# Final normalisation phase: staging buffers for the residual rows, load order, and where the two expert outputs are added to the node features

A Trainium2 kernel in Tile, reviewed for correctness before it was run.

## The reference

~~~python
import numpy as np
import jax
import jax.numpy as jnp
def _softmax(x, axis=-1):
    return jax.nn.softmax(x, axis=axis)
def _gelu(x):
    return jax.nn.gelu(x, approximate=True)
def _silu(x):
    return jax.nn.silu(x)
def _sigmoid(x):
    return jax.nn.sigmoid(x)
def _layernorm(x, axis=-1, eps=1e-05):
    m = jnp.mean(x, axis=axis, keepdims=True)
    v = jnp.var(x, axis=axis, keepdims=True)
    return (x - m) / jnp.sqrt(v + eps)
def _scatter_add(tgt, idx, src, axis=0):
    return tgt.at[idx].add(src)
def _segment_sum(src, seg, n):
    return jax.ops.segment_sum(src, seg, n)
kernel_name = 'mk_gnn_resnorm_d1_gnn_r8_d3ed68'
def setup_inputs(seed: int=0):
    np.random.seed(seed)
    _w = jnp.asarray
    def _rec_inputs():
        import jax
        import jax.numpy as jnp
        _gk = jax.random.key(seed)
        x = -0.0002928 + 1 * jax.random.normal(jax.random.fold_in(_gk, 1), (12500, 256), jnp.float32)
        _s = jax.random.randint(jax.random.fold_in(_gk, 2), (100000,), 0, 12500, jnp.int32)
        _d = jax.random.randint(jax.random.fold_in(_gk, 3), (100000,), 0, 12500, jnp.int32)
        _loop = jnp.arange(12500, dtype=jnp.int32)
        src = jnp.concatenate([_s, _d, _loop])
        dst = jnp.concatenate([_d, _s, _loop])
        _o = jnp.argsort(dst, stable=True)
        src = src[_o]
        dst = dst[_o]
        return (x, src, dst)
    x, src, dst = _rec_inputs()
    def _L0_gnn_setup():
        import jax, jax.numpy as jnp
        import numpy as np
        N_NODES = 2048
        N_EDGES = 32768
        D_IN = 256
        D = 256
        H = 512
        E = 64
        TOP_K = 2
        CAP = 1024
        BN_EPS = 1e-05
        def _moe_ff(x, Wg, bg, w1, b1, w2, b2):
            N = x.shape[0]
            logits = x @ Wg + bg
            vals, idx = jax.lax.top_k(logits, TOP_K)
            gates = jax.nn.softmax(vals, axis=-1)
            e_flat = idx.reshape(-1)
            g_flat = gates.reshape(-1)
            tok = jnp.arange(N * TOP_K) // TOP_K
            order = jnp.argsort(e_flat)
            e_s, tok_s, g_s = (e_flat[order], tok[order], g_flat[order])
            counts = jnp.bincount(e_flat, length=E)
            offs = jnp.concatenate([jnp.zeros((1,), counts.dtype), jnp.cumsum(counts)[:-1]])
            rank = jnp.arange(N * TOP_K) - offs[e_s]
            valid = rank < CAP
            slot = jnp.where(valid, e_s * CAP + rank, E * CAP)
            buf = jnp.zeros((E * CAP + 1, D), x.dtype).at[slot].set(x[tok_s])
            h = buf[:E * CAP].reshape(E, CAP, D)
            h1 = jax.nn.gelu(jnp.einsum('ecd,edh->ech', h, w1) + b1[:, None, :], approximate=False)
            h2 = jnp.einsum('ech,ehd->ecd', h1, w2) + b2[:, None, :]
            out_buf = h2.reshape(E * CAP, D)
            y_s = jnp.where(valid[:, None], out_buf[jnp.minimum(slot, E * CAP - 1)], 0.0)
            return jnp.zeros((N, D), x.dtype).at[tok_s].add(g_s[:, None] * y_s)
        def _forward(feats, W_gc, b_gc, W_res, b_res, Wg, bg, w1, b1, w2, b2, gamma, beta, src, dst):
            n = feats.shape[0]
            ones = jnp.ones((src.shape[0],), feats.dtype)
            deg_out = jnp.clip(jax.ops.segment_sum(ones, src, num_segments=n), 1.0)
            deg_in = jnp.clip(jax.ops.segment_sum(ones, dst, num_segments=n), 1.0)
            h = feats * jax.lax.rsqrt(deg_out)[:, None]
            m = jax.ops.segment_sum(h[src], dst, num_segments=n) * jax.lax.rsqrt(deg_in)[:, None]
            gc = m @ W_gc + b_gc
            x = gc + (feats @ W_res + b_res)
            core = _moe_ff(x, Wg, bg, w1, b1, w2, b2)
            y = x + core
            mean = jnp.mean(y, axis=0)
            var = jnp.mean((y - mean) ** 2, axis=0)
            return (y - mean) * jax.lax.rsqrt(var + BN_EPS) * gamma + beta
        key = jax.random.key(seed)
        ks = jax.random.split(key, 16)
        s = lambda d: 1.0 / np.sqrt(d)
        inp = {'feats': jax.random.normal(ks[0], (N_NODES, D_IN), jnp.float32), 'W_gc': jax.random.normal(ks[1], (D_IN, D), jnp.float32) * s(D_IN), 'b_gc': jnp.zeros((D,), jnp.float32), 'W_res': jax.random.normal(ks[2], (D_IN, D), jnp.float32) * s(D_IN), 'b_res': jnp.zeros((D,), jnp.float32), 'Wg': jax.random.normal(ks[3], (D, E), jnp.float32) * s(D), 'bg': jnp.zeros((E,), jnp.float32), 'w1': jax.random.normal(ks[4], (E, D, H), jnp.float32) * s(D), 'b1': jnp.zeros((E, H), jnp.float32), 'w2': jax.random.normal(ks[5], (E, H, D), jnp.float32) * s(H), 'b2': jnp.zeros((E, D), jnp.float32), 'gamma': jnp.ones((D,), jnp.float32), 'beta': jnp.zeros((D,), jnp.float32), 'src': jax.random.randint(ks[6], (N_EDGES,), 0, N_NODES), 'dst': jax.random.randint(ks[7], (N_EDGES,), 0, N_NODES)}
        return inp
    _L0_gnn_all = _L0_gnn_setup()
    _L0_gnn_in = {k: v for k, v in _L0_gnn_all.items() if k in ('W_gc', 'b_gc', 'W_res', 'b_res', 'Wg', 'bg', 'w1', 'b1', 'w2', 'b2', 'gamma', 'beta')}
    del _L0_gnn_all
    return {'x': x, 'src': src, 'dst': dst, 'L0_gnn_W_gc': _L0_gnn_in['W_gc'], 'L0_gnn_b_gc': _L0_gnn_in['b_gc'], 'L0_gnn_W_res': _L0_gnn_in['W_res'], 'L0_gnn_b_res': _L0_gnn_in['b_res'], 'L0_gnn_Wg': _L0_gnn_in['Wg'], 'L0_gnn_bg': _L0_gnn_in['bg'], 'L0_gnn_w1': _L0_gnn_in['w1'], 'L0_gnn_b1': _L0_gnn_in['b1'], 'L0_gnn_w2': _L0_gnn_in['w2'], 'L0_gnn_b2': _L0_gnn_in['b2'], 'L0_gnn_gamma': _L0_gnn_in['gamma'], 'L0_gnn_beta': _L0_gnn_in['beta']}
def reference(x, src, dst, L0_gnn_W_gc, L0_gnn_b_gc, L0_gnn_W_res, L0_gnn_b_res, L0_gnn_Wg, L0_gnn_bg, L0_gnn_w1, L0_gnn_b1, L0_gnn_w2, L0_gnn_b2, L0_gnn_gamma, L0_gnn_beta):
    import jax
    import jax.numpy as jnp
    def _L0_gnn_ref(feats, W_gc, b_gc, W_res, b_res, Wg, bg, w1, b1, w2, b2, gamma, beta, src, dst):
        import jax, jax.numpy as jnp
        import numpy as np
        N_NODES = 2048
        N_EDGES = 32768
        D_IN = 256
        D = 256
        H = 512
        E = 64
        TOP_K = 2
        CAP = 1024
        BN_EPS = 1e-05
        def _moe_ff(x, Wg, bg, w1, b1, w2, b2):
            N = x.shape[0]
            logits = x @ Wg + bg
            vals, idx = jax.lax.top_k(logits, TOP_K)
            gates = jax.nn.softmax(vals, axis=-1)
            e_flat = idx.reshape(-1)
            g_flat = gates.reshape(-1)
            tok = jnp.arange(N * TOP_K) // TOP_K
            order = jnp.argsort(e_flat)
            e_s, tok_s, g_s = (e_flat[order], tok[order], g_flat[order])
            counts = jnp.bincount(e_flat, length=E)
            offs = jnp.concatenate([jnp.zeros((1,), counts.dtype), jnp.cumsum(counts)[:-1]])
            rank = jnp.arange(N * TOP_K) - offs[e_s]
            valid = rank < CAP
            slot = jnp.where(valid, e_s * CAP + rank, E * CAP)
            buf = jnp.zeros((E * CAP + 1, D), x.dtype).at[slot].set(x[tok_s])
            h = buf[:E * CAP].reshape(E, CAP, D)
            h1 = jax.nn.gelu(jnp.einsum('ecd,edh->ech', h, w1) + b1[:, None, :], approximate=False)
            h2 = jnp.einsum('ech,ehd->ecd', h1, w2) + b2[:, None, :]
            out_buf = h2.reshape(E * CAP, D)
            y_s = jnp.where(valid[:, None], out_buf[jnp.minimum(slot, E * CAP - 1)], 0.0)
            return jnp.zeros((N, D), x.dtype).at[tok_s].add(g_s[:, None] * y_s)
        def _forward(feats, W_gc, b_gc, W_res, b_res, Wg, bg, w1, b1, w2, b2, gamma, beta, src, dst):
            n = feats.shape[0]
            ones = jnp.ones((src.shape[0],), feats.dtype)
            deg_out = jnp.clip(jax.ops.segment_sum(ones, src, num_segments=n), 1.0)
            deg_in = jnp.clip(jax.ops.segment_sum(ones, dst, num_segments=n), 1.0)
            h = feats * jax.lax.rsqrt(deg_out)[:, None]
            m = jax.ops.segment_sum(h[src], dst, num_segments=n) * jax.lax.rsqrt(deg_in)[:, None]
            gc = m @ W_gc + b_gc
            x = gc + (feats @ W_res + b_res)
            core = _moe_ff(x, Wg, bg, w1, b1, w2, b2)
            y = x + core
            mean = jnp.mean(y, axis=0)
            var = jnp.mean((y - mean) ** 2, axis=0)
            return (y - mean) * jax.lax.rsqrt(var + BN_EPS) * gamma + beta
        return _forward(feats, W_gc, b_gc, W_res, b_res, Wg, bg, w1, b1, w2, b2, gamma, beta, src, dst)
    x = _layernorm(x + _L0_gnn_ref(x, L0_gnn_W_gc, L0_gnn_b_gc, L0_gnn_W_res, L0_gnn_b_res, L0_gnn_Wg, L0_gnn_bg, L0_gnn_w1, L0_gnn_b1, L0_gnn_w2, L0_gnn_b2, L0_gnn_gamma, L0_gnn_beta, src, dst), axis=-1)
    return x
_drawn_inputs = setup_inputs
def setup_inputs(seed=0):
    import zlib
    import numpy as np
    out = dict(_drawn_inputs(seed))
    spreads = {'L0_gnn_b_gc': (0.0, 0.1),
     'L0_gnn_b_res': (0.0, 0.1),
     'L0_gnn_bg': (0.0, 0.1),
     'L0_gnn_b1': (0.0, 0.1),
     'L0_gnn_b2': (0.0, 0.1),
     'L0_gnn_gamma': (1.0, 0.2),
     'L0_gnn_beta': (0.0, 0.1)}
    factors = {}
    for name, (base, spread) in spreads.items():
        noise = np.random.default_rng([zlib.crc32(name.encode()), seed]).standard_normal(out[name].shape)
        drawn = base * np.exp(spread * noise) if base else spread * noise
        out[name] = jnp.asarray(drawn.astype(out[name].dtype))
    for name, factor in factors.items():
        out[name] = (out[name] * factor).astype(out[name].dtype)
    return out
~~~

## The kernel before

This version passed the check below.

Parts that the change does not touch are left out, as marked.

~~~python
import heapq
from contextlib import ExitStack
import concourse.bass as bass
import concourse.tile as tile
from concourse import mybir
from concourse._compat import with_exitstack
F32 = mybir.dt.float32
F16 = mybir.dt.float16
BF16 = mybir.dt.bfloat16
I32 = mybir.dt.int32
U32 = mybir.dt.uint32
AF = mybir.ActivationFunctionType
ALU = mybir.AluOpType
AX = mybir.AxisListType
PSUM = bass.MemoryType.PSUM
DRAM = bass.MemoryType.DRAM
P = 128
N = 12500
D = 256
H = 512
E = 64
CAP = 1024
EPS = 1e-5
M = 212500
NT = (N + P - 1) // P
NP = NT * P
RAG = N - (NT - 1) * P
EP = 125
EC = M // EP
G = 25
GA = 8
GD = G - GA
KG = EC // G
CK = 4
SW = 78
SEG = -(-EC // SW)
RK = 8
GR = 12
HG = 34
HC = HG * GR
HE = HC * P
L = 1624
NL = -(-(M - HE) // L)
UG = HG + NL
MC = UG * GR
SKIP = L - GR * P
BITS = SKIP.bit_length()
LAST = M - HE - (NL - 1) * L
assert LAST <= GR * P
ROWS = MC - (GR - -(-LAST // P))
PA = 40
CA = PA * GR
PW = 14 * P
NPW = 2 * NP // PW
W = P
SL = 64
NE = 104
EA = 40
EX = 16
ET = 56
NOWHERE = 2 * NP
BEHIND = (1 << 14) - 1
MARK = 256
SHIFT = 23
H_STEP = (GR * P * N << 8) // M
L_STEP = (L * N << 8) // M
L_FROM = HE * N // M
# ... lines 68 to 76 left out
TU = 16
TA = 52
NA = TA * P
ZR = NP - NA
TOKENS_A = [
# ... lines 82 to 85 left out
TOKENS_B = [
# ... lines 87 to 90 left out
ORDER_B = [p // 2 + p % 2 * (E // 2) for p in range(E)]
SIZES_B = [TOKENS_B[r] for r in ORDER_B]
MOST_A = TOKENS_A[0] * TU
RPT = 4
NTAB = E * RPT
assert max(TOKENS_A[0], TOKENS_B[0]) * TU <= RPT * P
WIDE = 3
RPE = CAP // P
NSLOT = E * RPE
WROW = 2 * H + 4 * D + 4
OUTSIDE = 1000000.0
GROUPS = [(t, 7) for t in range(0, 91, 7)] + [(91, 6)]
UNITS = TA // 4
D2 = D + 2
LOADS = [(t, 8) for t in range(0, 96, 8)] + [(96, 1), (97, 1)]
NODES_B = [(t, 4) for t in range(TA, 96, 4)] + [(96, 1), (97, 1)]
DL = D + E
# ... lines 108 to 136 left out
):
    nc = tc.nc
    V, S, T, GP = nc.vector, nc.scalar, nc.tensor, nc.gpsimd
    DVE, SP = mybir.EngineType.DVE, mybir.EngineType.SP
    EVERY = {
        mybir.EngineType.PE, DVE, mybir.EngineType.Activation, mybir.EngineType.Pool, SP,
    }
    dram = ctx.enter_context(tc.tile_pool(name="dram", bufs=1, space=DRAM))
    const = ctx.enter_context(tc.tile_pool(name="const", bufs=1))
    h_d = dram.tile([N, D], F32, name="h_d")
    xa_d = dram.tile([NA, D2], F32, name="xa_d")
    xb_d = dram.tile([N - NA, D2], F32, name="xb_d")
    xw_d = dram.tile([ZR, DL], F32, name="xw_d")
    oa_d = dram.tile([sum(TOKENS_A) * TU, D], F32, name="oa_d")
    og_d = dram.tile([E * CAP + P, D], F32, name="og_d")
    acc_d = dram.tile([1 + NPW, P, PW], F32, name="acc_d")
    z_d = dram.tile([2 * ZR + E * CAP, D], F32, name="z_d")
    def rows(t):
        return P if t < NT - 1 else RAG
    def whole(ap):
        return ap[: (NT - 1) * P].rearrange("(t p) d -> p t d", p=P)
    def part_of(ap, t0, n):
        if t0 < NT - 1:
            return whole(ap)[:, t0 : t0 + n]
        return ap[t0 * P : N].rearrange("(t p) d -> p t d", t=1)
    r_in = const.tile([P, NT], F32)
    d_in = const.tile([P, NT], F32)
    root = const.tile([P, NT], F32)
    d_out = const.tile([P, NT], F32)
    route = ctx.enter_context(tc.tile_pool(name="route", bufs=1))
    total = route.tile([P, E], F32)
    tables = route.tile([P, 2, 2, NSLOT], I32)
    snd = route.tile([P, NTAB], BF16)
    total_a = route.tile([P, E], F32)
    slot_a = route.tile([P, NSLOT], I32)
    pos_a = route.tile([P, 2, TA], I32)
    ix_n = route.tile([P, 2, NT], F32)
    rk_n = route.tile([P, 2, NT], F32)
    from_a = route.tile([E, E], F32)
    exp_a = route.tile([1, 2, E], I32)
    over_a = route.tile([1, 1], F32)
    room = route.tile([1, 2, E], F32)
    stat = route.tile([P, 2, 25, 6], F32)
# ... lines 180 to 183 left out
    accp = ctx.enter_context(tc.tile_pool(name="acc", bufs=1))
    acc = accp.tile([P, 2 * NP], F32)
# ... lines 186 to 188 left out
    edge = edge_stack.enter_context(tc.tile_pool(name="edge", bufs=1))
    wcat = edge.tile([P, 4, DL], F32)
    bias = edge.tile([P, DL], F32)
    src_col = edge.tile([P, MC], I32)
    rel = edge.tile([P, MC], F32)
    mark = edge.tile([P, NL * GR], BF16)
    n0_row = edge.tile([1, UG], I32)
    n0_b = edge.tile([P, UG], F32)
    bad = edge.tile([P, 10], F32)
    fits = edge.tile([P, 2], F32)
    n0_lane = edge.tile([P, 1], F32)
    unfit_i = edge.tile([1, 1], I32)
    bad_n = edge.tile([1, 1], I32)
# ... lines 202 to 213 left out
    def rsqrt(pool, o, d, tag=""):
        shape = [d.shape[0], d.shape[1]]
        r = pool.tile(shape, F32, name="rsq_r" + tag)
        S.activation(r, d, AF.Sqrt)
        V.reciprocal(r, r)
        q = pool.tile(shape, F32, name="rsq_q" + tag)
# ... lines 220 to 224 left out
    ps2 = sums.enter_context(tc.tile_pool(name="s_ps2", bufs=2, space=PSUM))
    ps1 = sums.enter_context(tc.tile_pool(name="s_ps1", bufs=1, space=PSUM))
    inner = sums.enter_context(ExitStack())
    one = inner.enter_context(tc.tile_pool(name="s_one", bufs=1))
    hp = inner.enter_context(tc.tile_pool(name="s_hot", bufs=5))
    sp2 = inner.enter_context(tc.tile_pool(name="s_out", bufs=2))
    tab = ps1.tile([P, NSLOT], F32, name="tab")
    banks = [ps1.tile([P, 4 * P], F32, name=f"bank{i}") for i in range(2)]
    p_banks = [ps1.tile([P, 4 * P], F32, name=f"p{i}") for i in range(2)]
    yp_a = ps1.tile([P, 2, D], F32, name="yp_a")
    hp_a = banks[1]
    RR, RINGS, OR = 4, 5, 4
    ring_all = one.tile([P, RINGS * RR * D1], F32, name="ring")
# ... lines 238 to 242 left out
    line = line_stack.enter_context(tc.tile_pool(name="line", bufs=1))
    HALF = (L + 2) // 2
    raw = line.tile([P, 2 * L + 2 * HALF], F32, name="lines")
# ... lines 246 to 251 left out
    n_left = line.tile([P, 1], F32, name="n_left")
# ... lines 253 to 297 left out
    lane_b = const.tile([P, P], BF16)
# ... lines 299 to 302 left out
    diff = const.tile([P, P], I32)
    GP.iota(diff, pattern=[[1, P]], base=0, channel_multiplier=-1)
    place = const.tile([P, SW], F32)
# ... lines 306 to 309 left out
    part_i = const.tile([P, 1], I32)
    GP.iota(part_i, pattern=[[1, 1]], base=0, channel_multiplier=1)
    slots = const.tile([P, NTAB], F16)
# ... lines 313 to 330 left out
    idents = const.tile([P, 2 * P], F32)
# ... lines 332 to 336 left out
    ones_f = const.tile([P, P], F32)
    V.memset(ones_f, 1.0)
    lane = const.tile([P, P], F32)
    V.tensor_copy(lane, lane_b)
    before = const.tile([P, P], BF16)
    V.tensor_scalar(before, diff, 0.0, None, op0=ALU.is_gt)
    below = const.tile([P, E], F32)
    V.tensor_scalar(below, diff[:, :E], 0.0, None, op0=ALU.is_lt)
    ones_b = const.tile([P, P], BF16)
    V.memset(ones_b, 1.0)
    part = const.tile([P, 1], F32)
    V.tensor_copy(part, part_i)
    inside = const.tile([P, 1], F32)
    V.tensor_scalar(inside, part, RAG - 0.5, None, op0=ALU.is_lt)
    back = const.tile([P, 1], F32)
    V.tensor_scalar_mul(back, part, -1.0)
    steps = const.tile([P, P], F32)
    V.tensor_scalar(steps, diff, 1.0, -0.5, op0=ALU.is_equal, op1=ALU.mult)
    V.scalar_tensor_tensor(steps, ident, 0.5, steps, op0=ALU.mult, op1=ALU.add)
    wrap = const.tile([P, P], F32)
# ... lines 357 to 359 left out
    zero = hp.tile([P, OR, W], F32, name="o")
# ... lines 361 to 372 left out
    root_at = const.tile([P, 1], F32)
# ... lines 374 to 376 left out
    for k, to in enumerate((src_col, rel)):
        S.copy(f_cols[:, k, :full], g_cols[:, k, :full])
        S.copy(f_cols[:last_n, k, full], g_cols[:last_n, k, full])
        q = ps2.tile([P, 4 * P], F32, name="q")
# ... lines 381 to 413 left out
    NS = SEG * RK
# ... lines 415 to 440 left out
    OH = 6
# ... lines 442 to 501 left out
    n0_p = ps2.tile([P, 4 * P], F32, name="q")
# ... lines 503 to 586 left out
    KEPT = 2 * P
# ... lines 588 to 645 left out
    def marking():
# ... lines 647 to 650 left out
        def first():
            V.scalar_tensor_tensor(
                l_buf[:, :NL], n0_b[:NL, HG:UG], 1.0, ident[:NL, :NL],
                op0=ALU.mult, op1=ALU.mult, accum_out=n0_lane[:NL],
            )
# ... lines 656 to 734 left out
    LAG, LAG_B = 11, 7
    AHEAD = 12
# ... lines 737 to 753 left out
    def sync(i, on):
        tc.add_manual_dep(
# ... lines 756 to 768 left out
    def free_turn(t):
        turning[0] -= 1
        next_turn(t)
    spare = flat.bitcast(F32)
    o_of, o_last, row_last = {}, {}, {}
    chain = {}
    o_sum = edge.tile([P, 16], F32)
    BACK = 3
    block_last = {}
    p_of, s_of = {}, {}
    def one_hot(c):
        assert c < laid_to[0]
        u, j = divmod(c, OR)
        if j == 0:
            o_of[u] = hp.tile([P, OR, W], F32, name="o")
# ... lines 784 to 793 left out
    def row(c):
# ... lines 795 to 798 left out
        if c >= EA + EX:
            i = GP.indirect_dma_start(
                out=h_row[:, :D],
                out_offset=None,
# ... lines 803 to 823 left out
        if c == ROWS - 1:
            chain["rows"] = i
        if k == RR - 1 and turn_of is not None:
            row_last[turn_of] = i
# ... lines 828 to 848 left out
    def out_of(g, n, t):
        if g % 2 == 0:
            s_of["s"] = sp2.tile([P, 2, D1], F32, name="s")
# ... lines 852 to 864 left out
    def turn(g, s, t):
        q = ps2.tile([P, 4 * P], F32, name="q")
        for h in range(2):
            chain["turn"] = T.transpose(
                q[:, h * P : (h + 1) * P], s[:, h * P : (h + 1) * P], ident
            )
        later(t, lambda t: to_nodes(g, q, t), share_of(g))
    begins = {}
    begun, added, started, nodes_go = [0], [0], [-100], [False]
    BETWEEN = 12
    def to_nodes(g, q, t):
# ... lines 876 to 888 left out
        )
        m = acc2[:, :, bass.ds(n0, W)]
        V.tensor_add(m, q[:, : 2 * P].rearrange("p (h n) -> p h n", h=2), m)
        free_turn(t)
# ... lines 893 to 910 left out
    def fetch(t0):
# ... lines 912 to 914 left out
        xt = xts[t0] = two.tile([P, 2, DL], F32, name="xt", bufs=3)
        if t0 < TA:
            xt, of = xt[:, :, :D], x[t0 * P : t0 * P + (n - 1) * P + r]
        else:
            assert t0 in made and (t0 < NT - 2 or NT - 1 in made)
            of = xw_d[t0 * P - NA : t0 * P - NA + (n - 1) * P + r]
        S.dma_start(xt[:r, :n], of.rearrange("(t p) d -> p t d", p=r))
    made = set()
    m_x = [piece(6)[:, i * 2 * D : (i + 1) * 2 * D] for i in range(2)]
    m_xT = [piece(NPW - 1)[:, i * 4 * P : (i + 1) * 4 * P] for i in range(2)]
    m_o = [piece(6)[:, 4 * D : 4 * D + DL], piece(NPW - 1)[:, 8 * P : 8 * P + DL]]
    def make(t0, t):
        n, r = (2, P) if t0 < NT - 2 else (1, rows(t0))
        u = (t0 - TA + 1) // 2
        v = m_x[u % 2].rearrange("p (i d) -> p i d", d=D)
# ... lines 930 to 934 left out
        def turned(t):
            q = ps2.tile([P, 4 * P], F32, name="q").rearrange("p (i k n) -> p i k n", i=2, k=2)
            for i in range(n):
                for k in range(2):
                    T.transpose(q[:, i, k, :r], v[:r, i, k * P : (k + 1) * P], ident[:r, :r])
            at_row(t + 3, lambda t: copied(q, t))
        def copied(q, t):
# ... lines 942 to 961 left out
    def nodes(t0, n, t):
        r = rows(t0)
        fetch(t0 + n)
        xt = xts.pop(t0)
        early = t0 < TA
        v = {}
        def of(name, shape, dt=F32, bufs=None):
            v[name] = two.tile(shape, dt, name=name, bufs=bufs or 3)
            return v[name]
        def scale(t):
            for i in range(n):
                S.activation(
                    xt[:r, i, :D], xt[:r, i, :D], AF.Copy, scale=root[:r, t0 + i : t0 + i + 1]
                )
            later(t, lambda t: hold(t, turn_x))
        def turn_x(t):
            v["q"] = ps2.tile([P, 4 * P], F32, name="q")
            q = v["q"].rearrange("p (i k n) -> p i k n", i=2, k=2)
            for i in range(n):
                for k in range(2):
                    T.transpose(
                        q[:, i, k, :r], xt[:r, i, k * P : (k + 1) * P], ident[:r, :r]
                    )
            later(t, turned)
# ... lines 986 to 996 left out
        def dense(of_pair, t):
            to = {i: gps[i if len(of_pair) > 1 else 0] for i in of_pair}
            for i, g in to.items():
                a = (t0 + i) * P
                for k in range(2):
                    chain["dense"] = T.matmul(
                        g[:r], acc2[:, k, a : a + r], wcat[:, k],
                        start=k == 0, stop=k == 1 and not early,
                    )
                for k in range(2 * early):
                    T.matmul(
                        g[:r], v["xT"][:, i, k, :r], wcat[:, 2 + k], start=False, stop=k == 1
                    )
            later(t, lambda t: summed(to, t), 0.3)
        def summed(to, t):
# ... lines 1012 to 1015 left out
            for i, g in to.items():
                V.scalar_tensor_tensor(
                    v["y"][:r, i], g[:r], r_in[:r, t0 + i : t0 + i + 1],
                    bias[:r] if early else xt[:r, i],
                    op0=ALU.mult, op1=ALU.add,
                )
# ... lines 1022 to 1070 left out
        def keep(t):
            S.copy(
                acc2[:r, :, t0 * P : (t0 + n) * P].rearrange("p h (t d) -> p t h d", d=P),
                v["y"][:r, :n, :D].rearrange("p t (h d) -> p t h d", h=2),
            )
        def count(t):
            both = v["both"]
            for i in range(n):
                T.matmul(pps[:r, i], before[:r, :r], both[:r, i], start=True, stop=i == 0)
                if i:
                    T.matmul(pps[:r, i], ones_b[:r, :r], both[:r, 0], start=False, stop=True)
            for i in range(n):
                chain["count"] = T.matmul(
# ... lines 1084 to 1127 left out
        def entries(i, k, t):
            at = two.tile([P, NTAB], BF16, name="at", bufs=4)
# ... lines 1130 to 1133 left out
            vals = two.tile([P, 2, P], BF16, name="vals", bufs=4)
# ... lines 1135 to 1174 left out
    ROWS_A = sum(TOKENS_A) * TU
    dense_a = flat[:, 3 * D : 3 * D + -(-ROWS_A // P)]
    parts_a = [(i, 0, n * TU) for i, n in enumerate(TOKENS_A)]
    END_A = ROWS - 14 + 20
    exp_b = route.tile([1, 2, E], I32)
    over_b = route.tile([1, 1], F32)
    over_n = route.tile([1, 1], I32)
    def order_b(t):
# ... lines 1183 to 1188 left out
        ord_p = ps2.tile([P, 4 * P], F32, name="q")[:1, : 2 * E]
# ... lines 1190 to 1192 left out
        free_turn(t)
    def order_of(one, total, room, ord_p, exp, over, by_turns=False):
        junk, cnt, pos, perm = one([E, E]), one([E, 1]), one([E, 2]), one([E, E])
        V.scalar_tensor_tensor(
            junk, total[:E], 1.0, ident[:E, :E], op0=ALU.mult, op1=ALU.mult, accum_out=cnt
        )
        V.tensor_scalar(
# ... lines 1200 to 1224 left out
    def begin_a(t):
        order_p = ps2.tile([P, 4 * P], F32, name="q")
# ... lines 1227 to 1244 left out
        )
        V.tensor_scalar_mul(junk, ident[:E, :E], cnt)
        base_p = order_p[:, 2 * E : 3 * E]
        T.matmul(base_p, ones_f[:E], junk, start=True, stop=True)
# ... lines 1249 to 1282 left out
        def columns(q):
            i, b, m = parts_a[q]
            if i % 4 == 0:
                _, regs["sp", i // 4] = nc.values_load_multi_w_load_instructions(
# ... lines 1287 to 1289 left out
                    max_val=E - 1,
                    skip_runtime_bounds_check_because="exp_a is an order of the experts",
                )
            e = regs["sp", i // 4][i % 4]
# ... lines 1294 to 1343 left out
        def fetch_rows(q):
            for c in gathers_of(q):
# ... lines 1346 to 1350 left out
                turns[0] += 1
                GP.indirect_dma_start(
                    out=g,
                    out_offset=None,
# ... lines 1355 to 1358 left out
        def turn_rows(q, k0, t):
            z = ps2.tile([P, 4 * P], F32, name="q")
# ... lines 1361 to 1365 left out
            while a < to:
# ... lines 1367 to 1369 left out
                for c in range(2):
                    if p0:
                        assert w == 0
                        T.matmul(
                            by[:, c, :P], g[:, c * P : (c + 1) * P],
                            idents[:, p0 : p0 + P], start=True, stop=True, is_transpose=True,
                        )
                    else:
                        T.transpose(
                            by[:, c, w : w + n], g[:n, c * P : (c + 1) * P], ident[:n, :n]
                        )
                w += n
# ... lines 1382 to 1508 left out
    def weigh(i):
        for c in range(2):
            T.transpose(w_p[:, c * P : (c + 1) * P], wcat[:, i, c * P : (c + 1) * P], ident)
        S.copy(wT, w_p[:, : 2 * P].rearrange("p (c o) -> p c o", c=2))
    def weigh_b(i):
# ... lines 1514 to 1546 left out
    def lay(j, which, t):
        v = l_out[which]
        q = ps2.tile([P, 4 * P], F32, name="q").rearrange("p (a b) -> p a b", b=P)
        for i in range(4):
            T.transpose(
                q[:, i, :NL], v[:, (j + i) * P : (j + i + 1) * P], ident[:NL, :NL]
            )
        at_row(t + 4, lambda t: laid(j, which, q, t))
# ... lines 1555 to 1608 left out
    def tally(k, a, n):
        for j in range(a, a + n):
            if j < GD:
                T.matmul(
                    deg, o_los[k % 3][:, j], o_his[k % 3][:, j], start=k + j == 0, stop=False
                )
            else:
# ... lines 1616 to 1622 left out
    def counted_b():
        T.matmul(deg, steps, s_sb, start=False, stop=True)
    def counted_c():
        V.tensor_scalar_max(d_out, deg, 1.0)
# ... lines 1627 to 1645 left out
    BY_DVE = 2
    for i, (t0, n) in enumerate(first):
        for k in range(n - BY_DVE):
            at_row(5 * i + k, lambda t, a=t0 + k: scaled(a, 1, True))
        at_row(5 * i + 2, lambda t, a=t0 + n - BY_DVE: scaled(a, BY_DVE, False))
        at_row(5 * i + 5, lambda t, t0=t0, n=n: h_out(t0, n))
    for i, (t0, n) in enumerate(second):
# ... lines 1653 to 1674 left out
    COUNT_FROM, COUNT_TO = 108, CA - 26
# ... lines 1676 to 1702 left out
    MARKS = 8
# ... lines 1704 to 1727 left out
    phase.__exit__(None, None, None)
    line_stack.close()
    unfit = nc.values_load(bad_n[0:1, 0:1])
    with tc.If(unfit > 0), ExitStack() as stack:
        two = stack.enter_context(tc.tile_pool(name="g_two", bufs=2))
        a, b, r_o = (two.tile([P, NT], F32, name=n, bufs=1) for n in ("w_a", "w_b", "w_o"))
        weight(r_o, d_out, a, b)
        with tc.For_i(0, NT - 1, 1) as t:
            v = two.tile([P, D], F32, name="r_c")
# ... lines 1737 to 1739 left out
        v = two.tile([P, D], F32, name="r_c")
# ... lines 1741 to 1745 left out
        def everywhere(e, n):
            s_c = two.tile([P, 1], I32, name="s_c")
            d_i = two.tile([P, 1], I32, name="d_i")
# ... lines 1749 to 1754 left out
            d_c = two.tile([P, 1], F32, name="d_c")
            V.tensor_copy(d_c, d_i)
            r_c = two.tile([P, D], F32, name="r_c")
            GP.indirect_dma_start(
                out=r_c,
                out_offset=None,
# ... lines 1761 to 1763 left out
            with tc.For_i(0, NT, 1) as t:
                o_c = two.tile([P, P], F32, name="o_c")
                V.tensor_scalar(o_c, lane, d_c, None, op0=ALU.is_equal)
                V.tensor_scalar_add(d_c, d_c, float(-P))
                p_c = ps2.tile([P, 4 * P], F32, name="q").rearrange("p (a b) -> p a b", b=P)
# ... lines 1769 to 1772 left out
                T.matmul(p_c[:, 2, 0:1], o_c, ones_f[:, 0:1], start=True, stop=True)
                m = acc2[:, :, bass.ds(t * P, P)]
                V.tensor_add(m, p_c[:, 0:2], m)
                m = d_in[:, bass.ds(t, 1)]
# ... lines 1777 to 1786 left out
        )
    nodes_stack = sums.enter_context(ExitStack())
    two = nodes_stack.enter_context(tc.tile_pool(name="s_two", bufs=2))
    gps = [b[:, :DL] for b in banks]
    began_a = [False]
    pps = banks[0][:, DL : DL + 3 * E].rearrange("p (k e) -> p k e", e=E)
    def cleared(pieces, a=0):
# ... lines 1794 to 1806 left out
    with tc.manual_schedule(engines=EVERY):
        fetch(0)
        at_row(CA + 1, lambda t: cleared([2, NPW // 2 + 2], KEPT))
        for i in range(4):
# ... lines 1811 to 1819 left out
        go(CA, ROWS)
    nodes_stack.close()
    inner.close()
    phase = tc.manual_schedule(engines=EVERY)
    phase.__enter__()
    held, second, node, to = (h1_a[0][:, k * NTAB : (k + 1) * NTAB] for k in range(4))
    tab_b = tab[:, :NTAB]
    GP.iota(
        to, pattern=[[CAP, E], [P, RPT]], base=2 * ZR, channel_multiplier=1,
        allow_small_or_imprecise_dtypes=True,
# ... lines 1830 to 1834 left out
    def slots_b():
# ... lines 1836 to 1838 left out
        V.tensor_tensor(slot[:, 1], to, slot[:, 0], op=ALU.add)
    sums.close()
    edge_stack.close()
    with ExitStack() as stack:
        wp = stack.enter_context(tc.tile_pool(name="w", bufs=3, reuse_waits="tile"))
        one = stack.enter_context(tc.tile_pool(name="x_one", bufs=1, reuse_waits="tile"))
        two = stack.enter_context(tc.tile_pool(name="x_two", bufs=2, reuse_waits="tile"))
        ps1 = stack.enter_context(tc.tile_pool(name="x_ps1", bufs=1, space=PSUM))
        ps2 = stack.enter_context(tc.tile_pool(name="x_ps2", bufs=2, space=PSUM))
        REGS = 4
        def load(e):
            of_e = wpack[bass.ds(e, 1)].rearrange("a p f -> p (a f)")
            w1 = wp.tile([P, 2 * H], F32, name="w1")
            nc.sync.dma_start(w1, of_e[:, : 2 * H])
            b1 = wp.tile([P, 4], F32, name="b1")
            nc.sync.dma_start(b1, of_e[:, 2 * H + 4 * D :])
            return w1, b1
        def load_b(e):
            of_e = wpack[bass.ds(e, 1)].rearrange("a p f -> p (a f)")
            w2 = wp.tile([P, 4 * D], F32, name="w2")
            nc.sync.dma_start(w2, of_e[:, 2 * H : 2 * H + 4 * D])
            bb = wp.tile([P, D], F32, name="bb")
            nc.sync.dma_start(bb, b2[bass.ds(e, 1)].to_broadcast([P, D]))
            return w2, bb
        def gather(at, n, of=xb_d):
            xg = []
            for k in range(n):
                g = two.tile([P, D2], F32, name="xg", bufs=13)
                GP.indirect_dma_start(
                    out=g,
                    out_offset=None,
# ... lines 1870 to 1874 left out
        def turn(xg):
            n = len(xg)
            xtp = ps1.tile([P, 2, 4 * P], F32, name="xtp")
            for k in range(n):
                for c in range(2):
                    T.transpose(
                        xtp[:, c, k * P : (k + 1) * P], xg[k][:, c * P : (c + 1) * P], ident
                    )
            xT = two.tile([P, 2, WIDE * P], F32, name="xT")
            V.tensor_copy(xT[:, :, : n * P], xtp[:, :, : n * P])
            return xT
        def hidden(w1, b1, xT, m):
            w1 = w1.rearrange("p (c h) -> p c h", h=H)
            h1 = two.tile([P, 4, WIDE * P], F32, name="h1")
            per = 4 if m <= P else 2 if m <= 2 * P else 1
            for j0 in range(0, 4, per):
                if j0 == 2:
                    yield h1
                hp = ps2.tile([P, 4 * P], F32, name="hp", bufs=3)
# ... lines 1894 to 1905 left out
        def gates_of(xg, second):
            gate = two.tile([P, 4], F32, name="gate", bufs=4)
# ... lines 1908 to 1913 left out
        def products(w2, bb, h1, m):
            w2 = w2.rearrange("p (c d) -> p c d", d=D)
            for k in range(-(-m // P)):
                r = min(P, m - k * P)
                yp = ps2.tile([P, D], F32, name="yp")
# ... lines 1919 to 1923 left out
                yo = two.tile([P, D], F32, name="yo", bufs=6)
                V.tensor_add(yo[:r], yp[:r], bb[:r])
                yield k, r, yo
        def outputs(w2, bb, at, gate, h1, m, between=None):
            for k, r, yo in products(w2, bb, h1, m):
                if k and between:
                    between()
                V.tensor_scalar_mul(yo[:r], yo[:r], gate[:r, k : k + 1])
                st = GP.indirect_dma_start(
                    out=z_d,
                    out_offset=bass.IndirectOffsetOnAxis(ap=at[:r, k : k + 1], axis=0),
# ... lines 1935 to 1940 left out
        def brought(u):
            y = two.tile([P, 4, D2], F32, name="cy")
# ... lines 1943 to 1946 left out
        def bring(at, i, k, of=oa_d, o=None, behind=None):
            if o is None:
                o = two.tile([P, D], F32, name="co", bufs=6)
            g = GP.indirect_dma_start(
                out=o,
                out_offset=None,
# ... lines 1953 to 1963 left out
        def turned_nodes(y, u, h):
            q = ps1.tile([P, 4 * P], F32, name="cq")
            for i in range(4):
                T.transpose(q[:, i * P : (i + 1) * P], y[:, i, h * P : (h + 1) * P], ident)
            to = acc2[:, h, bass.ds(u * 4 * P, 4 * P)]
            yield
            S.copy(to, q)
# ... lines 1971 to 1974 left out
        AHEAD = 3
        xg, given, given_b, regs, gate = {}, {}, {}, {}, {}
        snd_sorted = one.tile([P, NTAB], F32)
        def columns_of(i):
            _, regs["dve", i // REGS] = nc.values_load_multi_w_load_instructions(
# ... lines 1980 to 1982 left out
                max_val=(E - 1) * RPT,
                skip_runtime_bounds_check_because="exp_b is an order of the experts",
            )
        def weights_of(q):
# ... lines 1987 to 1989 left out
            if i % REGS == 0:
                _, regs["sp", i // REGS] = nc.values_load_multi_w_load_instructions(
# ... lines 1992 to 1994 left out
                    max_val=E - 1,
                    skip_runtime_bounds_check_because="exp_b is an order of the experts",
                )
            given[i] = load(regs["sp", i // REGS][i % REGS])
# ... lines 1999 to 2036 left out
        AT_ONCE, A_STEP = 24, 4
        assert AT_ONCE <= len(spots) and NA - 14 * D >= AT_ONCE // 8 * 4 * P
        FROM = AT_ONCE // A_STEP - 1
# ... lines 2040 to 2068 left out
        def next_gather():
            if gathers:
                gathers.pop(0)()
            else:
                GP.memset(one.tile([1, 1], F32, name="between"), 0.0)
        for u in range(2):
            y_of(u)
        stops = {2: "rows", 4: "turn", 8: "dense", 10: "count"}
        for n, o in enumerate(spots[:AT_ONCE]):
            bring_next(o, chain[stops[n]] if n in stops else None)
# ... lines 2079 to 2132 left out
        with tc.If(nc.values_load(over_n[0:1, 0:1]) > 0):
            whole_t = flat.bitcast(F32)[:, : 2 * NSLOT].rearrange("p (k s) -> p k s", k=2)
            slot = flat[:, 2 * NSLOT :].rearrange("p (k s) -> p k s", k=2)
            assert 5 * NSLOT <= NA
            second, node, blocks, columns, numbers = (
# ... lines 2138 to 2140 left out
            snd = whole_t[:, 0]
            GP.iota(
                numbers, pattern=[[P, NT]], base=P, channel_multiplier=0,
                allow_small_or_imprecise_dtypes=True,
            )
            GP.iota(
                columns, pattern=[[1, NSLOT]], base=0, channel_multiplier=0,
                allow_small_or_imprecise_dtypes=True,
            )
            V.memset(whole_t, 0.0)
            for a, (t_from, t_to) in enumerate(((0, TA), (TA, NT))):
                with tc.For_i(t_from, t_to, 1) as t:
                    tp = ps1.tile([P, 2, 4 * P], F32, name="xtp")[:, 0]
                    for k in range(2):
                        ix, rk = (
                            two.tile([P, 1], F32, name=f"{name}{k}")
# ... lines 2157 to 2160 left out
                        blk = two.tile([P, 1], I32, name=f"blk{k}")
                        V.tensor_copy(blk, rk)
                        V.tensor_single_scalar(blk, blk, 7, op=ALU.arith_shift_right)
                        lo, code = (
                            two.tile([P, 1], F32, name=f"{name}{k}") for name in ("lo", "code")
# ... lines 2166 to 2177 left out
                        number = two.tile([P, 1], F32, name=f"number{k}")
# ... lines 2179 to 2181 left out
                        at = two.tile([P, NSLOT], BF16, name=f"at_c{k}", bufs=1)
                        V.tensor_scalar(at, columns, code, None, op0=ALU.is_equal)
                        vals = two.tile([P, 2, P], BF16, name=f"vals{k}", bufs=1)
# ... lines 2185 to 2191 left out
                    V.tensor_add(whole_t[:, a], tp, whole_t[:, a])
            GP.iota(
                blocks, pattern=[[0, E], [P, RPE]], base=0, channel_multiplier=1,
                allow_small_or_imprecise_dtypes=True,
# ... lines 2196 to 2211 left out
            V.tensor_copy(snd, second)
            GP.iota(
                columns, pattern=[[CAP, E], [P, RPE]], base=2 * ZR, channel_multiplier=1,
                allow_small_or_imprecise_dtypes=True,
# ... lines 2216 to 2223 left out
            with tc.For_i(0, E, 1) as e:
                w1, w2 = load(e), load_b(e)
                at = two.tile([P, RPE], I32, name="at")
# ... lines 2227 to 2231 left out
            none = two.tile([P, D], F32, name="yo", bufs=6)
            V.memset(none, 0.0)
            nc.sync.dma_start(og_d[E * CAP :], none)
            late_a = one.tile([P, 2, TA], F32)
# ... lines 2236 to 2241 left out
            with tc.For_i(0, UNITS, 1) as u:
                y = brought(u)
                at = two.tile([P, 2, 4], I32, name="at3")
# ... lines 2245 to 2253 left out
            with tc.For_i(0, E, 1) as e:
                w1, w2 = load(e), load_b(e)
                at = two.tile([P, 2, RPE], I32, name="at2")
                V.tensor_copy(at, slot[:, :, bass.ds(e * RPE, RPE)])
                second = two.tile([P, RPE], F32, name="second")
# ... lines 2259 to 2262 left out
                    *_, h1 = hidden(*w1, turn(g), 2 * P)
                    for _ in outputs(*w2, at[:, 1, b : b + 2], gb, h1, 2 * P):
                        pass
    with ExitStack() as stack:
        one = stack.enter_context(tc.tile_pool(name="f_one", bufs=1, reuse_waits="tile"))
        two = stack.enter_context(tc.tile_pool(name="f_two", bufs=2, reuse_waits="tile"))
        xq = stack.enter_context(tc.tile_pool(name="f_x", bufs=6, reuse_waits="tile"))
        zq_stack = stack.enter_context(ExitStack())
        zq = zq_stack.enter_context(tc.tile_pool(name="f_z", bufs=4, reuse_waits="tile"))
        ps1 = stack.enter_context(tc.tile_pool(name="f_ps1", bufs=1, space=PSUM))
        ps2 = stack.enter_context(tc.tile_pool(name="f_ps2", bufs=5, space=PSUM))
        gam = one.tile([P, 2], F32)
        nc.sync.dma_start(gam, gamma.rearrange("(h p) -> p h", p=P))
        bet = one.tile([P, 2], F32)
        nc.sync.dma_start(bet, beta.rearrange("(h p) -> p h", p=P))
        z4 = z_d[: 2 * ZR].rearrange("(k t p) d -> p k t d", p=P, k=2)
        root_of = one.tile([P, 1], F32)
        S.activation(root_of, ones_f[:, 0:1], AF.Sqrt)
        for t0, n in NODES_B:
            r = rows(t0)
            zt = zq.tile([P, 2, 4, D], F32, name="zt")
            for k in range(2):
                nc.sync.dma_start(zt[:r, k, :n], z4[:r, k, t0 - TA : t0 - TA + n])
            if n == 1:
                y = acc2[:r, :, t0 * P : (t0 + 1) * P]
                for k in range(2):
                    V.tensor_add(y, y, zt[:r, k, 0].rearrange("p (h d) -> p h d", h=2))
                if t0 == 96:
                    continue
                t0 = 96
            else:
                V.tensor_add(zt[:, 0], zt[:, 0], zt[:, 1])
            for h in range(2):
                q = ps2.tile([P, 4, P], F32, name="q")
                at = 0
                for i in range(min(4, NT - t0)):
                    t = t0 + i
                    r = rows(t)
                    y = acc2[:r, h, t * P : (t + 1) * P]
                    if n == 1:
                        T.transpose(q[:, i, :r], y, ident[:r, :r])
                    else:
                        T.matmul(q[:, i], y, ident, start=True, stop=False, is_transpose=True)
                        T.matmul(
                            q[:, i], zt[:, 0, i, h * P : (h + 1) * P], ident,
                            start=False, stop=True,
                        )
                    at += r
                q = q.rearrange("p a b -> p (a b)")[:, :at]
                V.bn_stats(stat[:, h, t0 // 4], q)
                S.copy(acc2[:, h, t0 * P : t0 * P + at], q)
        order = LOADS[:1] + LOADS[12:] + LOADS[1:12]
        sets = [[0], [1, 2], [3, 4], [5, 6], [7, 8], [9, 10], [11, 12], [13]]
        xt = {}
        def fetch(k):
            if k < len(order):
                t0, n = order[k]
                xt[k] = (xq_b if 6 <= k < 10 else xq).tile([P, 8, D], F32, name="z")
                nc.sync.dma_start(xt[k][: rows(t0), :n], part_of(x, t0, n))
        zq_stack.close()
        xq_b = stack.enter_context(tc.tile_pool(name="f_xb", bufs=4, reuse_waits="tile"))
        for k in range(10):
            fetch(k)
        mv = one.tile([P, 2, 2, 2], F32)
        for h in range(2):
            V.bn_aggr(mv[:, h, 0], stat[:, h, :24])
            V.bn_aggr(mv[:, h, 1], stat[:, h, 24])
        full, rest = 24 * 512 / N, (N - 24 * 512) / N
        mean = one.tile([P, 2], F32)
        var = one.tile([P, 2], F32)
        gap = one.tile([P, 2], F32)
# ... lines 2334 to 2339 left out
        amp = one.tile([P, 2], F32)
        rsqrt(one, amp, var, "_f")
        V.tensor_mul(amp, amp, gam)
        base = one.tile([P, 2], F32)
        V.tensor_mul(base, mean, amp)
        V.tensor_sub(base, bet, base)
        d_amp = one.tile([P, 2, P], F32)
        d_base = one.tile([P, 2, P], F32)
        for h in range(2):
            V.tensor_scalar_mul(d_amp[:, h], ident, amp[:, h : h + 1])
            V.tensor_scalar_mul(d_base[:, h], ident, base[:, h : h + 1])
        for g, units in enumerate(sets):
            st = two.tile([P, 16, 6], F32, name="st")
            if g == 1:
                V.memset(st, 0.0)
            m, gap, ve, less, rs, q_ = (
                two.tile([P, 16], F32, name=name)
                for name in ("m", "gap", "ve", "less", "rs", "rsq")
            )
            V_ = GP if g < len(sets) - 2 else V
            at = 0
            for u in units:
                t0, n = order[u]
                r = rows(t0)
                z = xt[u][:r, :n]
                by_act = u % 2
                squared = not by_act and n == 8
                for h in range(2 * by_act):
                    y = acc2[:, h, t0 * P : (t0 + n - 1) * P + r]
                    if u in (1, 3, 5):
                        GP.tensor_scalar(
                            y, y, amp[:, h : h + 1], base[:, h : h + 1],
                            op0=ALU.mult, op1=ALU.add,
# ... lines 2373 to 2377 left out
                for i in range(0, n, 2):
                    k = min(2, n - i)
                    q = ps2.tile([P, 4, P], F32, name="q")
                    for j in range(k):
                        t = t0 + i + j
                        if not by_act:
                            T.matmul(
                                q[:r, 2 * j : 2 * j + 2].rearrange("p a b -> p (a b)"),
                                ones_f[:, :r], d_base.rearrange("p a b -> p (a b)"),
                                start=True, stop=False,
                            )
                        for h in range(2):
                            to, y = q[:r, 2 * j + h], acc2[:, h, t * P : t * P + r]
                            if by_act:
                                T.transpose(to, y, ident)
                            else:
                                T.matmul(to, y, d_amp[:, h], start=False, stop=h == 1)
                    if squared:
                        for j in range(k):
# ... lines 2397 to 2407 left out
                if squared:
                    V.tensor_scalar_mul(m[:, of], m[:, of], -1.0 / D)
                    for i in range(n):
                        S.activation(
                            two.tile([P, D], F32, name="junk"), z[:, i], AF.Square,
# ... lines 2413 to 2435 left out
            for u in units:
                t0, n = order[u]
                r = rows(t0)
                z = xt[u][:r, :n]
                for i in range(n):
                    if u % 2 == 0 and n == 8:
                        GP.tensor_scalar(
                            z[:, i], z[:, i], rs[:, at : at + 1], m[:, at : at + 1],
                            op0=ALU.mult, op1=ALU.add,
# ... lines 2445 to 2448 left out
                            bias=m[:r, at : at + 1], scale=rs[:r, at : at + 1],
                        )
                    at += 1
                    if i == n - 1 or u == 13 and i == 3:
                        b = 4 if u == 13 and i == n - 1 else 0
                        nc.sync.dma_start(part_of(out, t0 + b, i + 1 - b), z[:, b : i + 1])
                fetch(u + 10)
def kernel(**inputs):
    import numpy as np
    import concourse.bacc as bacc
    from concourse.bass_utils import run_bass_kernel_spmd
    a = {k.removeprefix("L0_gnn_"): np.asarray(v) for k, v in inputs.items()}
    w1 = a["w1"].reshape(E, 2, P, H).transpose(0, 2, 1, 3).reshape(E, P, 2 * H)
# ... lines 2462 to 2477 left out
    }
    nc = bacc.Bacc("TRN2", target_bir_lowering=False, num_devices=1)
    arrays, args = {}, {}
    for name, v in given.items():
        v = np.ascontiguousarray(v)
        arrays[f"in_{name}"] = v
        args[name] = nc.dram_tensor(
            f"in_{name}", v.shape, mybir.dt.from_np(v.dtype), kind="ExternalInput"
        ).ap()
    args["out"] = nc.dram_tensor("out_0", (N, D), F32, kind="ExternalOutput").ap()
# ... lines 2488 to 2492 left out
~~~

## The change

The last phase starts loading the residual input rows before the expert outputs are combined, instead of after. A four-slot pool takes four of the full-size blocks early. A six-slot pool stages the expert outputs first and then holds six later blocks, while the two one-tile blocks go into the idle routing table. The node features are added to one expert output on GpSimd and the sum is completed on VectorE, so TensorE does one plain transpose per tile half instead of a transpose plus an accumulating matmul.

~~~diff
--- before.py
+++ after.py
@@ -2265,23 +2265,37 @@
                         pass
     with ExitStack() as stack:
         one = stack.enter_context(tc.tile_pool(name="f_one", bufs=1, reuse_waits="tile"))
         two = stack.enter_context(tc.tile_pool(name="f_two", bufs=2, reuse_waits="tile"))
-        xq = stack.enter_context(tc.tile_pool(name="f_x", bufs=6, reuse_waits="tile"))
-        zq_stack = stack.enter_context(ExitStack())
-        zq = zq_stack.enter_context(tc.tile_pool(name="f_z", bufs=4, reuse_waits="tile"))
+        zq = stack.enter_context(tc.tile_pool(name="f_z", bufs=6, reuse_waits="tile"))
+        xq = stack.enter_context(tc.tile_pool(name="f_x", bufs=4, reuse_waits="tile"))
         ps1 = stack.enter_context(tc.tile_pool(name="f_ps1", bufs=1, space=PSUM))
         ps2 = stack.enter_context(tc.tile_pool(name="f_ps2", bufs=5, space=PSUM))
         gam = one.tile([P, 2], F32)
         nc.sync.dma_start(gam, gamma.rearrange("(h p) -> p h", p=P))
         bet = one.tile([P, 2], F32)
         nc.sync.dma_start(bet, beta.rearrange("(h p) -> p h", p=P))
         z4 = z_d[: 2 * ZR].rearrange("(k t p) d -> p k t d", p=P, k=2)
+        order = LOADS[:1] + LOADS[12:] + LOADS[1:12]
+        sets = [[0], [1, 2], [3, 4], [5, 6], [7, 8], [9, 10], [11, 12], [13]]
+        xt = {}
+        def fetch(k):
+            t0, n = order[k]
+            if n == 1:
+                at = (t0 - 96) * D
+                xt[k] = flat.bitcast(F32)[:, None, at : at + D]
+            elif 6 <= k < 12:
+                xt[k] = zq.tile([P, 8, D], F32, name="zt")
+            else:
+                xt[k] = xq.tile([P, 8, D], F32, name="z")
+            nc.sync.dma_start(xt[k][: rows(t0), :n], part_of(x, t0, n))
+        for k in (0, 3, 4, 5):
+            fetch(k)
         root_of = one.tile([P, 1], F32)
         S.activation(root_of, ones_f[:, 0:1], AF.Sqrt)
         for t0, n in NODES_B:
             r = rows(t0)
-            zt = zq.tile([P, 2, 4, D], F32, name="zt")
+            zt = zq.tile([P, 8, D], F32, name="zt").rearrange("p (k t) d -> p k t d", k=2)
             for k in range(2):
                 nc.sync.dma_start(zt[:r, k, :n], z4[:r, k, t0 - TA : t0 - TA + n])
             if n == 1:
                 y = acc2[:r, :, t0 * P : (t0 + 1) * P]
@@ -2290,8 +2304,11 @@
                 if t0 == 96:
                     continue
                 t0 = 96
             else:
+                y = acc2[:, :, t0 * P : (t0 + n) * P].rearrange("p h (t d) -> p h t d", d=P)
+                to = zt[:, 1].rearrange("p t (h d) -> p h t d", h=2)
+                GP.tensor_add(to, to, y)
                 V.tensor_add(zt[:, 0], zt[:, 0], zt[:, 1])
             for h in range(2):
                 q = ps2.tile([P, 4, P], F32, name="q")
                 at = 0
@@ -2301,28 +2318,14 @@
                     y = acc2[:r, h, t * P : (t + 1) * P]
                     if n == 1:
                         T.transpose(q[:, i, :r], y, ident[:r, :r])
                     else:
-                        T.matmul(q[:, i], y, ident, start=True, stop=False, is_transpose=True)
-                        T.matmul(
-                            q[:, i], zt[:, 0, i, h * P : (h + 1) * P], ident,
-                            start=False, stop=True,
-                        )
+                        T.transpose(q[:, i], zt[:, 0, i, h * P : (h + 1) * P], ident)
                     at += r
                 q = q.rearrange("p a b -> p (a b)")[:, :at]
                 V.bn_stats(stat[:, h, t0 // 4], q)
                 S.copy(acc2[:, h, t0 * P : t0 * P + at], q)
-        order = LOADS[:1] + LOADS[12:] + LOADS[1:12]
-        sets = [[0], [1, 2], [3, 4], [5, 6], [7, 8], [9, 10], [11, 12], [13]]
-        xt = {}
-        def fetch(k):
-            if k < len(order):
-                t0, n = order[k]
-                xt[k] = (xq_b if 6 <= k < 10 else xq).tile([P, 8, D], F32, name="z")
-                nc.sync.dma_start(xt[k][: rows(t0), :n], part_of(x, t0, n))
-        zq_stack.close()
-        xq_b = stack.enter_context(tc.tile_pool(name="f_xb", bufs=4, reuse_waits="tile"))
-        for k in range(10):
+        for k in (1, 2, *range(6, 12)):
             fetch(k)
         mv = one.tile([P, 2, 2, 2], F32)
         for h in range(2):
             V.bn_aggr(mv[:, h, 0], stat[:, h, :24])
@@ -2451,9 +2454,10 @@
                     at += 1
                     if i == n - 1 or u == 13 and i == 3:
                         b = 4 if u == 13 and i == n - 1 else 0
                         nc.sync.dma_start(part_of(out, t0 + b, i + 1 - b), z[:, b : i + 1])
-                fetch(u + 10)
+                if u in (0, 3):
+                    fetch(12 + u // 3)
 def kernel(**inputs):
     import numpy as np
     import concourse.bacc as bacc
     from concourse.bass_utils import run_bass_kernel_spmd
~~~

## The check

The check is the build for the chip, then a run in the instruction-level simulator with its race detector on. The run must end, and the outputs must be finite and agree with the reference within bounds. The ways it can end:

A. it passes
B. a data race: two accesses to the same memory (SBUF, PSUM or DRAM) that nothing orders, a PSUM bank conflict among them
C. a semaphore race: a wait that different increments can meet, or an increment or clear that is not ordered with a wait and can change what the wait sees
D. deadlock or hang: instructions wait on each other for ever, whether the build finds the cycle, the simulator stops, or the run times out
E. NaN or inf turns up in an output or on the way
F. wrong values: finite, but they differ from the reference by more than the check allows
G. a read of memory that was never written or still holds another tile's data, or an access out of bounds
H. the build refuses the kernel: no space, an operand or instruction that the hardware rules do not allow, or a check of the builder such as low-precision accumulation
I. the chip stops the program with an error

## The review, before the run

**Coverage of the loads.** `order` has 14 units: 0 is `(0, 8)`, 1 and 2 are tiles 96 and 97, and 3 to 13 are the blocks from 8 to 88. The fetches are `(0, 3, 4, 5)`, then `(1, 2, *range(6, 12))`, then `fetch(12 + u // 3)` at u = 0 and u = 3, which gives 12 and 13. Each unit is fetched exactly once and before the set that reads it.

**Slots.**
- `f_x` has 4 slots for tag `z`: units 0, 3, 4, 5, then 12 and 13. Unit 12 needs the slot of unit 0, and its fetch follows unit 0's store. Unit 13 likewise follows unit 3's store. The sync queue meets each store before the fetch that waits on it, so no cycle forms.
- `f_z` has 6 slots for tag `zt`: 13 tiles in the `NODES_B` loop, then units 6 to 11. Those six need all earlier `zt` tiles released. Each is released by its transposes, or by the in-place adds for tiles 96 and 97. None of these waits on a later fetch.
- Both shapes are `[P, 8, D]`, 8 KiB per partition. The total is 10 slots, 80 KiB, equal to the former 6 + 4. Space is unchanged.

**Routing table as staging.** `flat` appears to view `tables`, a tile of the `route` pool that lives for the whole kernel. It has 4 × 512 = 2048 words, and units 1 and 2 use words 0–255 and 256–511. Earlier readers, the expert phase and its fallback among them, precede these writes in the code on the same tile, so the write-after-read is tracked. No visible line of the last phase reads the table otherwise.

`flat.bitcast(F32)[:, None, at : at + D]` yields `[P, 1, D]`, which matches `part_of(x, t0, 1)`. For tile 97, 84 rows are written and `z = xt[u][:r, :n]` reads only those 84.

**The new sum.** `keep` stores `acc2[p, h, t*128+d] = y[p, t, h*128+d]`. The view `y` is `[P, 2, 4, 128]`. `to` is `zt[:, 1]` as `"p t (h d) -> p h t d"`, also `[P, 2, 4, 128]`, so elements pair correctly. Three free dimensions fit a tensor-tensor pattern, the steps (12544 at most) fit 16 bits, and GpSimd touches SBUF only.

`V.tensor_add(zt[:, 0], zt[:, 0], zt[:, 1])` then completes y + z0 + z1. It depends on the GpSimd write through the same tile.

**Overwriting `acc2`.** `S.copy(acc2[:, h, ...], q)` replaces the features that GpSimd read. The copy depends on q, q on `zt[:, 0]`, and that on the GpSimd add, which reads both halves. Both halves are therefore safe when h = 0 is overwritten.

**PSUM.** `q` is one bank. Four fp32 transposes fill disjoint columns and nothing accumulates afterwards. `bn_stats` and `S.copy` read the bank as before, under Tile's bank ordering. The pool is still 5 slots.

**Uninitialised reads.** The n = 4 cases all have 128 rows, and both k loads fill `zt`. The n = 1 cases touch only `[:r, k, 0]`. `acc2` columns for tiles 52 to 95 were already read whole by the old transposes.

**Names.** `at`, `t0` and `n` inside `fetch` are local. Rebinding `to` and `y` comes after the earlier closures have run, and the old code already rebound `to` in its last loop.

**Numerics.** All sums stay fp32. Only the order of a three-term addition changes.

**Least trusted place.** The inserted unit dimension of the `flat` view deserves the least trust. Lines not shown could merge `t` and `d` of `z`, and a builder strict about the step of a size-one dimension could refuse that. The second doubt is an unseen late use of `flat`. Neither has support in the visible code.

A 86%, B 3%, C 1%, D 2%, E 1%, F 2%, G 2%, H 3%, I 0%.

Forecast: A

## The result

The version passed the check. It also gave the right result on a Trainium2 chip.

## Which parts matter

Each of these was run through the same check:

- the change without its part at lines 2269 to 2271 (from `xq = stack.enter_context(tc.tile_pool(name="f_x", bufs=6, reuse_waits=`) of the kernel before: passed the check
- the change without its part at lines 2305 to 2309 (from `T.matmul(q[:, i], y, ident, start=True, stop=False, is_transpose=True)`) of the kernel before: gave wrong values ("output 0 (12500, 256): relative error 1.923e-01 (under 2e-2 is asked for); farthest at (9523, 197): -2.79842472076416 for -1.3841309547424316")

## Why

**The new sum.** The change moves the node features out of TensorE and into an elementwise sum. `GP.tensor_add(to, to, y)` adds them to `zt[:, 1]`, then `V.tensor_add(zt[:, 0], zt[:, 0], zt[:, 1])` completes y + z0 + z1. One plain `T.transpose(q[:, i], zt[:, 0, i, h * P : (h + 1) * P], ident)` follows.

The second run decides how these parts belong together. With the old `T.matmul(q[:, i], y, ident, start=True, stop=False, is_transpose=True)` and its accumulating partner left in, the GpSimd add stays too. The bank then receives y + (y + z0 + z1), so the features count twice. That run gave relative error 1.923e-01. Its farthest row, 9523, lies in tile 74, inside the tiles 52 to 95 that `NODES_B` handles four at a time. The other rows feel it as well, because `V.bn_stats` collects shared column statistics from the same `q`.

**Order of the adds.** VectorE reads `zt[:, 1]`, which GpSimd has just written through `to`, so Tile sees a read after a write on one tile. With the two lines swapped, y would land in a half that nothing reads afterwards, and the features would be lost without an error (not run).

**Layout.** `keep` stores features as `"p h (t d) -> p t h d"`. The new views, `"p h (t d) -> p h t d"` for `y` and `"p t (h d) -> p h t d"` for `to`, give the same element order. An exchanged `h` and `d` would add wrong columns (not run).

**Overwriting `acc2`.** `S.copy(acc2[:, h, t0 * P : t0 * P + at], q)` replaces the features. It needs `q`, the transposes need `zt[:, 0]`, and that needs the GpSimd add, which read both halves at once. The copy for h = 0 therefore cannot come before any read of y.

**Slots.** `NODES_B` makes 13 `zt` tiles, and units 6 to 11 then take the same six slots. `f_x` holds units 0, 3, 4 and 5. Units 12 and 13 are fetched at u = 0 and u = 3, just after the stores that free those slots.

The first run, with the old counts of 6 for `f_x` and 4 for `f_z`, also passed, so the exact split is not what keeps the version right. There, `fetch(10)` comes earlier in the code than the store of unit 6, and with four slots it is the fetch that must wait for unit 6's slot. That this build passed suggests the scheduler placed the fetch after the store. No printed schedule shows it.

The old guard `if k < len(order)` is gone, so the condition `u in (0, 3)` now bounds the index. Calling `fetch(12 + u // 3)` at every u would fetch unit 12 again at u = 1 and index past the end of `order` at u = 6 (not run).

**The borrowed table.** Units 1 and 2 sit in words 0 to 511 of `flat`. The visible uses of `flat` come earlier in the code, and the passing check ran with the race detector on.

**Not settled.** The definition of `flat` is left out above. Nothing shows whether the branch on `over_n`, which also uses `flat`, was taken. No run isolates the early loads or the table staging.

## On a chip

The result states that the version was also right on a Trainium2 chip, so its correctness on a chip is answered for that run. What remains open includes any input that goes the other way at the `over_n` branch, since the code makes the last phase reuse `flat` after it and nothing shown says which way the branch went.

## The review in hindsight

The forecast was right. The deciding step was tracing the sum as y + z0 + z1: it paired the stored layout of `keep` with the two new views, then followed `S.copy` back through `q` and `zt[:, 0]` to the GpSimd add that "reads both halves". The second run confirms that the added line and the removed accumulation form one pair.

The review did not spell out that keeping both would count y twice. It did note that the two adds complete y + z0 + z1 and that "nothing accumulates afterwards", which together imply that y enters once.

The slot argument holds for this version, but the first run shows that the 4 and 6 split was not critical. The review's reasoning from the order of the sync queue's instructions in the code fits this version; in the first run that order does not hold for `fetch(10)` and the store of unit 6, and the build passed all the same.

Its least trusted place, the inserted size-one dimension of the `flat` view, caused no refusal. That doubt was reasonable, since some lines that use `z` are left out above.

## What to carry to other kernels

When a term of a sum moves from a PSUM accumulation to an elementwise add, check that exactly one of the two remains; here keeping both gave finite, wrong values. When data is overwritten in place soon afterwards, follow the dependency from the overwrite back to every reader, including readers on another engine. When slots are moved from one pool to another, work out whether the counts decide correctness at all: here the old split passed as well.
